# A change to a kernel

A Trainium2 kernel in raw Bass. Each change is traced through the code before it is run; then its result is given, and at the end why.

## The inputs

From the reference program:

~~~python
kernel_name = 'mk_gnn_resnorm_d4_gnn_r32_69cb88'
~~~

The reference program's inputs, by name, type and shape:

~~~text
x: float32 [3125, 128]
src: int32 [103125]
dst: int32 [103125]
edge_weight: float32 [103125]
L0_gnn_weight: float32 [128, 128]
L0_gnn_b: float32 [128]
L1_gnn_W: float32 [128, 128]
L1_gnn_att_src: float32 [4, 32]
L1_gnn_att_dst: float32 [4, 32]
L1_gnn_gat_bias: float32 [128]
L1_gnn_skip_W: float32 [128, 128]
L1_gnn_skip_b: float32 [128]
L1_gnn_ln_g: float32 [128]
L1_gnn_ln_b: float32 [128]
L2_gnn_Wq: float32 [128, 128]
L2_gnn_Wk: float32 [128, 128]
L2_gnn_Wv: float32 [128, 128]
L2_gnn_Wo: float32 [128, 128]
L3_gnn_w1_l: float32 [128, 256]
L3_gnn_w1_r: float32 [128, 256]
L3_gnn_b1: float32 [256]
L3_gnn_w2_l: float32 [256, 128]
L3_gnn_w2_r: float32 [256, 128]
L3_gnn_b2: float32 [128]
~~~

## The kernel

This version passes the check below. Parts that the changes do not touch are left out, as marked.

~~~python
from contextlib import ExitStack
import concourse.bass as bass
from concourse import mybir
F32 = mybir.dt.float32
BF16 = mybir.dt.bfloat16
I32 = mybir.dt.int32
I16 = mybir.dt.int16
ALU = mybir.AluOpType
ACT = mybir.ActivationFunctionType
AX_X = mybir.AxisListType.X
P = 128
N = 3125
D = 128
E = 103125
NT = -(-N // P)
NP = NT * P
REST = N - (NT - 1) * P
BANK = 512
CW = 400
NCW = NP // CW
HALF = NP // 2
HB = NCW // 2
UN = 5
HEADS = 4
PAIR = 64
C = D // HEADS
NCH = -(-E // P)
ECT = -(-NCH // P)
# ... lines 29 to 31 left out
WD = 3
# ... lines 33 to 35 left out
LW = 8
LAPS = 4 * (NP // (4 * WD * LW))
ROWS = LAPS * LW * WD
WT = -(-(LAPS * LW + 1) // P)
# ... lines 40 to 42 left out
RING = 2
# ... lines 44 to 46 left out
ROUNDING = 1.5 * 2 ** 23
BIG = 1.0e30
# ... lines 49 to 54 stand in the diff
        self.x = ins["x"]
        self.src = ins["src"]
        self.dst = ins["dst"]
# ... lines 58 to 63 left out
        self.L1_gnn_gat_bias = ins["L1_gnn_gat_bias"]
        self.L1_gnn_skip_W = ins["L1_gnn_skip_W"]
        self.L1_gnn_skip_b = ins["L1_gnn_skip_b"]
        self.L1_gnn_ln_g = ins["L1_gnn_ln_g"]
        self.L1_gnn_ln_b = ins["L1_gnn_ln_b"]
        self.L2_gnn_Wq = ins["L2_gnn_Wq"]
        self.L2_gnn_Wk = ins["L2_gnn_Wk"]
# ... lines 71 to 78 left out
class NormBuffers:
    def __init__(self, sb, layer):
        self.s6 = sb(f"{layer}_ln_s6", [P, NT, 6])
        self.mean = sb(f"{layer}_ln_mean", [P, NT])
        self.dif = sb(f"{layer}_ln_dif", [P, NT])
        self.var = sb(f"{layer}_ln_var", [P, NT])
        self.root = sb(f"{layer}_ln_root", [P, NT])
def edge_tables(nc, k):
    with ExitStack() as ctx:
        def sb(name, shape, dt=F32):
            return ctx.enter_context(nc.sbuf_tensor(name, shape, dt))
        def sem(name):
            return ctx.enter_context(nc.semaphore(name))
# ... lines 92 to 95 left out
        pair = sb("pair", [P, ECT, P, 2])
# ... lines 97 to 117 left out
        own = sb("own", [P, WT, 2 * P])
# ... lines 119 to 125 left out
        end = sb("end", [P, WT])
        crowd = sb("crowd", [P, WT])
        first = sb("first", [P, WT])
        more = sb("more", [P, WT])
        past = sb("past", [P, WT])
        before = sb("before", [P, WT])
        nought = sb("nought", [P, 2 * (NP - ROWS) * NP // P])
        ps = ctx.enter_context(nc.psum_tensor("ps_tab", [P, 8, BANK], F32))
# ... lines 134 to 141 left out
        block = ctx.enter_context(nc.Block())
# ... lines 143 to 219 left out
            def step(ins):
                count[0] += 1
                ins.then_inc(dve_done, 1)
                dve.wait_ge(dve_done, count[0])
# ... lines 224 to 367 left out
        def sb(name, shape, dt=F32):
            return ctx.enter_context(nc.sbuf_tensor(name, shape, dt))
        def sem(name):
            return ctx.enter_context(nc.semaphore(name))
# ... lines 372 to 375 left out
        ps = ctx.enter_context(nc.psum_tensor("bm_ps", [P, 8, BANK], F32))
        used, lows, made, copied, redo_step, redo_made, redo_used, redo_copied, redo_stored = map(
            sem, ("bm_used", "bm_lows", "bm_made", "bm_copied", "bm_redo_step", "bm_redo_made", "bm_redo_used",
                  "bm_redo_copied", "bm_redo_stored"))
        stored = [[sem(f"bm_stored{s}{h}") for h in range(2)] for s in range(2)]
        block = ctx.enter_context(nc.Block())
# ... lines 382 to 517 left out
def tile_columns(t, width=D, per_bank=4):
    return t // per_bank, (t % per_bank) * width
def flat(ps, columns=NP):
    return ps[:, :, :].rearrange("p b c -> p (b c)")[:, 0:columns]
def tiles_of(ps):
    return flat(ps).rearrange("p (t d) -> p t d", d=D)
def project(pe, ps, left, weights):
    for t in range(NT):
        b, c = tile_columns(t)
        for n, (lt, w) in enumerate(zip(left, weights)):
            last = pe.matmul(ps[:, b, c:c + D], lt[:, t * P:(t + 1) * P], w, start=n == 0, stop=True,
                             skip_group_check=n > 0)
    return last
def turn(pe, ps, nodes, ident):
    for t in range(NT):
        b, c = tile_columns(t)
        last = pe.transpose(ps[:, b, c:c + P], nodes[:, t, :], ident)
    return last
# ... lines 536 to 538 left out
        last = pe.transpose(ps[:, b, c:c + P], feats[:, t * P:(t + 1) * P], ident)
# ... lines 540 to 543 left out
class Chain:
    def __init__(self, eng, sem):
        self.eng, self.sem, self.n = eng, sem, 0
    def step(self, ins):
        self.n += 1
        ins.then_inc(self.sem, 1)
        self.eng.wait_ge(self.sem, self.n)
def normalise(dve, ch, b, src, dst, var_ready, root_ready, n):
    for t in range(NT):
        last = dve.bn_stats(b.s6[:, t, :], src[:, t, :])
# ... lines 554 to 565 left out
    wide = [P, SPLIT, D]
    src, dst = src[:, 0:SPLIT], dst[:, 0:SPLIT]
# ... lines 568 to 570 left out
def normalise_rest(act, b, src, dst, var_ready, root_ready, n):
    act.wait_ge(var_ready, 2 * n - 1)
    act.activation(b.root[:], b.var[:], ACT.Sqrt).then_inc(root_ready, 1)
    act.wait_ge(var_ready, 2 * n)
    for t in range(SPLIT, NT):
        last = act.activation(dst[:, t], src[:, t], ACT.Identity, scale=b.root[:, t:t + 1], bias=b.mean[:, t:t + 1])
    last.then_inc(root_ready, 1)
def load_rows(sp, tile, matrix, t):
    return sp.dma_start(tile.rearrange("p (t h l) -> p t h l", t=1, l=SL), matrix[:, bass.ds(t, 1)])
# ... lines 580 to 590 left out
def mean_over_edges(nc, k, name, nodes, out_t, inv_deg, load_inv):
    with ExitStack() as ctx:
        def sem(what):
            return ctx.enter_context(nc.semaphore(f"{name}_{what}"))
        ring = ctx.enter_context(nc.sbuf_tensor(f"{name}_ring", [P, UN, NP], F32))
        left = ctx.enter_context(nc.sbuf_tensor(f"{name}_left", [P, UN, D], F32))
        counts = ctx.enter_context(nc.sbuf_tensor(f"{name}_counts", [P, UN, NP], BF16))
        parts = ctx.enter_context(nc.sbuf_tensor(f"{name}_parts", [P, UN, PARTS, D], BF16))
        ps = ctx.enter_context(nc.psum_tensor(f"{name}_ps", [P, 8, BANK], F32))
        loaded = [sem(f"loaded{u}") for u in range(UN)]
# ... lines 601 to 604 left out
        block = ctx.enter_context(nc.Block())
# ... lines 606 to 612 left out
        def _(sp):
            load_tiles(sp, k.count_sr, ring, used, loaded)
            if load_inv:
                sp.dma_start(inv_deg[:], k.inv_deg_d.partition_broadcast(P)).then_inc(inv_in, 16)
        @block.gpsimd
        def _(pool):
            with pool.Fori(0, NT // UN) as lap:
                for u in range(UN):
# ... lines 621 to 624 left out
                    own = ring[:, u, bass.ds(t * P, P)]
# ... lines 626 to 650 left out
        def _(dve):
            def few():
                with dve.Fori(0, NT // UN) as lap:
                    for u in range(UN):
# ... lines 655 to 664 left out
                        dve.tensor_copy(counts[:, u, :], ring[:, u, :]).then_inc(rounded, 1)
# ... lines 666 to 668 left out
            dve.wait_ge(used, UN + NT)
            if load_inv:
# ... lines 671 to 677 stand in the diff
        def sem(name):
            return ctx.enter_context(nc.semaphore(name))
        TWO = 2
        WIDE = TWO * P
        SUPERS = -(-NT // TWO)
        LAST = SUPERS - 1
# ... lines 684 to 690 left out
        GROUPS = ((0, 12), (12, 20), (20, 25))
        PLACES = (((0, 0, 3), (1, 3, 3), (2, 6, 3), (7, 9, 3)), ((0, 12, 3), (1, 15, 3), (2, 18, 2)),
# ... lines 693 to 699 stand in the diff
        count_t = sb("gr_count_t", [P, NT, WIDE])
        r = sb("gr_r", [P, TWO, NP])
        wide_watt = sb("gr_wide_watt", [P, HEADS, P])
        e_flat = e[:].rearrange("p t c -> p (t c)")
        XT = e_flat[:, 0:NP]
        HT = e_flat[:, NP:2 * NP]
        agg = r[:, 0, :]
        T = r[:, 1, :].rearrange("p (t d) -> p t d", d=D)
        left = e_flat[:, 0:UN * D].rearrange("p (u d) -> p u d", d=D)
# ... lines 709 to 716 left out
        eps = sb("gr_eps", [P, 1])
        norm = NormBuffers(sb, "gcn")
# ... lines 719 to 724 left out
        node = sb("gr_node", [P, TWO, TWO * (C + 1)])
        ps = ctx.enter_context(nc.psum_tensor("gr_ps", [P, 8, BANK], F32))
        spread, rows_made, rows_kept = map(sem, ("gr_spread", "gr_rows_made", "gr_rows_kept"))
        gcn_in = [sem(f"gr_gcn_in{u}") for u in range(UN)]
        (weights_in, gcn_left, gcn_used, sums_by_act, sums_by_dve, layered, rectified, turned_h, normed, var_ready,
         root_ready, x_ready, x_turned, xt_out, headed, heads_out, watt_step, padded) = map(
            sem, ("gr_weights_in", "gr_gcn_left", "gr_gcn_used", "gr_sums_by_act", "gr_sums_by_dve", "gr_layered",
                  "gr_rectified", "gr_turned_h", "gr_normed", "gr_var", "gr_root", "gr_x_ready", "gr_x_turned",
                  "gr_xt_out", "gr_headed", "gr_heads_out", "gr_watt_step", "gr_padded"))
        loaded = [sem(f"gr_loaded{j}") for j in range(TWO)]
        (set_up, looped, masked, bests, small, ranged, turned, raised, weighed, summed, drained, joined, kept, turned_n,
         taken_n, stored, held, opened, levelled,
         held_sp) = map(
            sem, ("gr_set_up", "gr_looped", "gr_masked", "gr_bests", "gr_small", "gr_ranged", "gr_turned", "gr_raised",
# ... lines 739 to 744 stand in the diff
        def need(eng, what, value):
            if not isinstance(value, int) or value > 0:
                eng.wait_ge(what, value)
        def is_super(g, which):
            return isinstance(g, int) and g == which
        def width(g):
            return 1 if is_super(g, LAST) else TWO
# ... lines 752 to 763 left out
        def counts_done(g):
            return g * 5 + (2 * width(g) + 1)
        @block.sync
        def _(sp):
# ... lines 768 to 780 stand in the diff
                    for j in range(width(g + 1)):
                        load(g + 1, j)
# ... lines 783 to 790 stand in the diff
            for s, a in ((0, k.L1_gnn_att_src), (1, k.L1_gnn_att_dst)):
                sp.dma_start(att[:, s].rearrange("p h c -> p (h c)"), a.rearrange("h c -> (h c)").partition_broadcast(P)
                             ).then_inc(weights_in, 16)
            with sp.Fori(0, NT // UN) as lap:
# ... lines 795 to 807 stand in the diff
            pool.memset(eps[:], EPS_LN).then_inc(set_up, 1)
            pool.memset(heads[:], 1.0).then_inc(set_up, 1)
            with pool.Fori(0, NT // UN) as lap:
                for u in range(UN):
                    t = lap * UN + u
                    pool.wait_ge(gcn_used, t + 1)
                    pool.tensor_copy(left[:, u, :].unsqueeze(1), k.X[:, bass.ds(t, 1), :]).then_inc(gcn_left, 1)
            def super_tile(g):
                for j in range(width(g)):
                    pool.wait_ge(loaded[j], g * 16 + 16)
                    own = count[:, j, bass.ds((g * TWO + j) * P, P)]
# ... lines 819 to 828 left out
        def _(pe):
# ... lines 830 to 850 left out
            def turn_x(n):
                pe.wait_ge(x_ready, n + 1)
                for t in range(*GROUPS[n]):
                    b, c = tile_columns(t)
                    last = pe.transpose(ps[:, b, c:c + P], k.X[:, t, :], k.ident[:])
                last.then_inc(x_turned, 1)
# ... lines 857 to 997 left out
        def _(act):
# ... lines 999 to 1009 left out
            def take_counts(g, part):
# ... lines 1011 to 1016 left out
                for j in range(w if part < 2 else 1):
                    act.wait_ge(turned_n, g * 5 + (part * w + j + 1))
# ... lines 1019 to 1022 left out
                    else:
                        act.activation(count_t[:, 2 * CUT, 0:w * P], ps[:, 0, 0:w * P], ACT.Copy).then_inc(taken_n, 1)
            def drain(g, h):
                act.wait_ge(summed, g * HEADS + (h + 1))
                act.activation(out_t[:], ps[:, 7, 0:P], ACT.Copy).then_inc(drained, 1)
# ... lines 1028 to 1035 stand in the diff
                    before = h > 0 or not is_super(g, 0)
                    for i in range(PIECES):
                        power(g, h, i)
# ... lines 1039 to 1058 left out
            def deviate(n):
                tiles = slice(*GROUPS[n])
                act.wait_ge(var_ready, n + 1)
                act.activation(norm.root[:, tiles], norm.var[:, tiles], ACT.Sqrt, scale=1.0 / D, bias=eps[:]
                               ).then_inc(root_ready, 1)
            def take_x(n):
                first, end = GROUPS[n]
                act.wait_ge(x_turned, n + 1)
                act.activation(XT[:, first * P:end * P], flat(ps)[:, first * P:end * P], ACT.Copy).then_inc(xt_out, 1)
            def take_heads(n):
                act.wait_ge(headed, n + 1)
                for b, first, tiles in PLACES[n]:
                    own = slice(first, first + tiles)
# ... lines 1072 to 1111 left out
        def _(dve):
# ... lines 1113 to 1212 left out
            steps = Chain(dve, normed)
# ... lines 1214 to 1239 left out
            best(0, 1, 0)
            best(0, 1, 1)
# ... lines 1242 to 1345 stand in the diff
        def sem(name):
            return ctx.enter_context(nc.semaphore(name))
        RING = 4
        PIECES = ((4, 0, 4), (5, 4, 4), (6, 8, 4), (4, 12, 4), (5, 16, 4), (6, 20, 4), (4, 24, 1))
# ... lines 1350 to 1372 stand in the diff
                step(t, t % RING, t // RING)
        def exists(t, by):
# ... lines 1375 to 1401 stand in the diff
                halves = 1 if (first + n) * P <= HALF else 2
                pe.wait_ge(weighed, t * 2 + (2 * RING + halves))
# ... lines 1404 to 1407 left out
                last.then_inc(turned, 1)
# ... lines 1409 to 1418 left out
            def step(t, u, lap):
# ... lines 1420 to 1427 left out
                if exists(t, 2):
                    score(t + 2, u + 2, 0)
# ... lines 1430 to 1447 stand in the diff
                    half = p[:, u % 2, s * HALF:(s + 1) * HALF]
                    act.activation(half, half, ACT.Exp, scale=-1.0, bias=low[:, u % 2]).then_inc(raised, 1)
            def take(t, i):
                bank, first, n = PIECES[i]
                act.wait_ge(turned, t * NPIECE + (2 * NPIECE + i + 1))
                act.activation(pt[:, i, 0:n * P], ps[:, bank, 0:n * P], ACT.Copy).then_inc(taken, 1)
            def step(t, u, lap):
                for i in range(3):
                    take(t, i)
                if exists(t, 2):
                    mask(t + 2, (u + 2) % RING, lap + (u + 2) // RING)
                if exists(t, 1):
# ... lines 1460 to 1467 stand in the diff
        def _(dve):
# ... lines 1469 to 1474 stand in the diff
                if s == 0:
                    hold(dve, turned, t * NPIECE + NPIECE, held)
                dve.tensor_tensor_reduce(
                    out=p[:, u % 2, s * HALF:(s + 1) * HALF].rearrange("p (b c) -> p b c", c=CW), in0=ps[:, 0:HB, 0:CW],
                    in1=closed[:, u % 2, s * HALF:(s + 1) * HALF].rearrange("p (b c) -> p b c", c=CW),
                    scale=1.0, scalar=3.0e38, op0=ALU.add, op1=ALU.min, accum_out=low_u[:, u % 2, s:s + 1]
                    ).then_inc(bounds, 1)
            def bound(t, u):
                dve.wait_ge(bounds, t * 2 + 4)
                dve.tensor_tensor(low[:, u % 2], low_u[:, u % 2, 0:1], low_u[:, u % 2, 1:2], ALU.min
                                  ).then_inc(bounded, 1)
# ... lines 1486 to 1492 stand in the diff
                dve.wait_ge(weighed, t * 2 + (2 * RING + 2))
                dve.tensor_copy(z[:, bass.ds(t, 1), :], z_u[:, u % 2].unsqueeze(1))
# ... lines 1495 to 1501 stand in the diff
                    bound(t + 1, u + 1)
                    weigh(t + 1, u + 1, 0)
                    weigh(t + 1, u + 1, 1)
                if exists(t, 2):
                    lowest(t + 2, u + 2, 0)
# ... lines 1507 to 1512 stand in the diff
            bound(0, 0)
            weigh(0, 0, 0)
# ... lines 1515 to 1518 left out
            dve.wait_ge(kept, NT + 1)
def finish_attention(nc, k, acc_t, z, deg):
    with ExitStack() as ctx:
        def sb(name, shape, dt=F32):
            return ctx.enter_context(nc.sbuf_tensor(name, shape, dt))
        def sem(name):
            return ctx.enter_context(nc.semaphore(name))
# ... lines 1526 to 1529 left out
        inv = sb("fa_inv", [P, NT])
# ... lines 1531 to 1533 left out
        T = sb("fa_t", [P, NT, D])
        b = NormBuffers(sb, "att")
        ps = ctx.enter_context(nc.psum_tensor("fa_ps", [P, 8, BANK], F32))
        loaded, joined, copied, projected, chain, var_ready, root_ready, x_ready, x_turned = map(
# ... lines 1538 to 1541 left out
        block = ctx.enter_context(nc.Block())
        @block.sync
        def _(sp):
            sp.dma_start(wv[:], k.L2_gnn_Wv).then_inc(loaded, 16)
            sp.dma_start(wo[:], k.L2_gnn_Wo).then_inc(loaded, 16)
            sp.wait_ge(deg_copied, 1)
            sp.dma_start(k.inv_deg_d.rearrange("(t p) -> t p", p=P), inv_t[:]).then_inc(stored, 16)
            sp.wait_ge(stored, 16)
# ... lines 1550 to 1563 left out
        def _(act):
            for n, joint in enumerate((wv_t, wvo)):
                act.wait_ge(joined, n + 1)
                act.activation(joint[:], ps[:, n, 0:D], ACT.Copy).then_inc(copied, 1)
            normalise_rest(act, b, T, k.X, var_ready, root_ready, 1)
            act.wait_ge(x_turned, 1)
            act.activation(k.XT[:, 0:NP], flat(ps), ACT.Copy)
        @block.vector
        def _(dve):
            ch = Chain(dve, chain)
# ... lines 1574 to 1592 left out
        def sb(name, shape, dt=F32):
            return ctx.enter_context(nc.sbuf_tensor(name, shape, dt))
        def sem(name):
            return ctx.enter_context(nc.semaphore(name))
# ... lines 1597 to 1603 left out
        ps = ctx.enter_context(nc.psum_tensor("sh_ps", [P, 8, BANK], F32))
        loaded, made, hid, y_made, y_out, own_made = map(
            sem, ("sh_loaded", "sh_made", "sh_hid", "sh_y_made", "sh_y_out", "sh_own_made"))
        block = ctx.enter_context(nc.Block())
# ... lines 1608 to 1637 left out
        def _(dve):
            dve.wait_ge(y_made, 1)
            dve.tensor_copy(Y[:], tiles_of(ps)).then_inc(y_out, 1)
# ... lines 1641 to 1649 left out
def finish_sage(nc, k, agg, own_t):
    with ExitStack() as ctx:
        def sb(name, shape, dt=F32):
            return ctx.enter_context(nc.sbuf_tensor(name, shape, dt))
        def sem(name):
            return ctx.enter_context(nc.semaphore(name))
        T = sb("fs_t", [P, NT, D])
        b = NormBuffers(sb, "sage")
        ps = ctx.enter_context(nc.psum_tensor("fs_ps", [P, 8, BANK], F32))
        chain, z_ready, gated, turned, var_ready, root_ready, x_ready, stored = map(
            sem, ("fs_chain", "fs_z", "fs_gated", "fs_turned", "fs_var", "fs_root", "fs_x", "fs_stored"))
        block = ctx.enter_context(nc.Block())
        @block.vector
        def _(dve):
            ch = Chain(dve, chain)
            dve.tensor_tensor(agg[:], agg[:], own_t[:], ALU.add).then_inc(z_ready, 1)
            dve.wait_ge(turned, 1)
            ch.step(dve.tensor_tensor(T[:], tiles_of(ps), k.X[:], ALU.add))
            normalise(dve, ch, b, T[:], T[:], var_ready, root_ready, 1)
            dve.sem_inc(x_ready, 1)
        @block.scalar
        def _(act):
            act.wait_ge(z_ready, 1)
            act.activation(agg[:], agg[:], ACT.Sigmoid).then_inc(gated, 1)
            normalise_rest(act, b, T, T, var_ready, root_ready, 1)
        @block.tensor
        def _(pe):
            pe.wait_ge(gated, 1)
            turn_back(pe, ps, agg, k.ident[:]).then_inc(turned, 1)
        @block.sync
        def _(sp):
            sp.wait_ge(x_ready, 1)
            sp.dma_start(k.out[0:(NT - 1) * P, :].rearrange("(t p) d -> p t d", p=P), T[:, 0:NT - 1, :]
                         ).then_inc(stored, 16)
            sp.dma_start(k.out[(NT - 1) * P:N, :], T[0:REST, NT - 1, :]).then_inc(stored, 16)
            sp.wait_ge(stored, 32)
def clear_semaphores(nc):
    free = nc.free_semaphores
    assert len(free) == max(free) - min(free) + 1
    with nc.Block() as block:
        @block.gpsimd
        def _(pool):
            pool.sem_clear(range(min(free), max(free) + 1))
def program(nc, ins, out):
    k = Kernel(ins, out)
    def dram(name, shape, dt=F32):
        return nc.dram_tensor(name, shape, dt, kind="Internal").ap()
    k.pairs_d = dram("edge_pairs", (2 * NCH * P,))
    adj = dram("adjacency", (2 * NP * NP,))
    k.adj_w = adj[0:2 * ROWS * NP].rearrange("(w p c) -> p w c", p=KEYS, c=2 * SL)
    k.adj_rest = adj[2 * ROWS * NP:2 * NP * NP].rearrange("(p c) -> p c", p=P)
    by_part = adj.rearrange("(t p h v l) -> v p t h l", p=P, h=HI, v=2, l=SL)
# ... lines 1702 to 1708 stand in the diff
            return ctx.enter_context(nc.sbuf_tensor(name, shape, dt))
        k.X = sb("X", [P, NT, D])
        k.ident = sb("ident", [P, P])
        k.zeros = sb("zeros", [P, CW], BF16)
        with ExitStack() as edges:
            def esb(name, shape, dt=F32):
                return edges.enter_context(nc.sbuf_tensor(name, shape, dt))
            k.chunk_in = [ctx.enter_context(nc.semaphore(f"chunk_in{b}")) for b in range(BATCHES)]
            k.own_in = [ctx.enter_context(nc.semaphore(f"own_in{b}")) for b in range(BATCHES)]
# ... lines 1718 to 1725 left out
            k.low_grid = esb("low_grid", [P, SL, 2], I16)
            edge_tables(nc, k)
# ... lines 1728 to 1748 stand in the diff
            finish_sage(nc, k, agg, own_t)
_INS = ["x", "src", "dst", "edge_weight", "L0_gnn_weight", "L0_gnn_b", "L1_gnn_W", "L1_gnn_att_src",
        "L1_gnn_att_dst", "L1_gnn_gat_bias", "L1_gnn_skip_W", "L1_gnn_skip_b", "L1_gnn_ln_g", "L1_gnn_ln_b",
# ... lines 1752 to 1768 left out
~~~

## The check

Each version is built for the chip and then run in the instruction-level simulator with its race detector on. The run must end, and the outputs must be finite and agree with the reference within bounds. A version can fail by a data race, a semaphore race, a deadlock, NaN or inf, wrong values, a read of memory that it has not written, or a refusal by the build. The simulator fills memory that was never written with NaN and refuses most reads of bytes that still belong to an earlier tile.

## Change 1, to the kernel above

~~~diff
--- before.py
+++ after.py
@@ -49,6 +49,7 @@
 EXACT = 256
 EPS_LN = 1e-5
 SPLIT = 14
+FULL_NODES = (NT - 1) * (C + 1)
 class Kernel:
     def __init__(self, ins, out):
         self.out = out
@@ -671,7 +672,7 @@
                 dve.wait_ge(inv_in, 16)
             dve.tensor_tensor(out_t[:].rearrange("p (b c) -> p b c", c=CW), ps[:, :, 0:CW],
                               inv_deg[:].rearrange("p (b c) -> p b c", c=CW), ALU.mult)
-def gcn_gat_rows(nc, k, heads, cols, e):
+def gcn_gat_rows(nc, k, heads, cols, e, count):
     with ExitStack() as ctx:
         def sb(name, shape, dt=F32):
             return ctx.enter_context(nc.sbuf_tensor(name, shape, dt))
@@ -693,7 +694,6 @@
                   ((4, 20, 3), (5, 23, 2)))
         PER_BANK = BANK // P
         TURNS = NT // PER_BANK + 1
-        count = sb("gr_count", [P, TWO, NP])
         closed = sb("gr_closed", [P, TWO, NP], BF16)
         big = sb("gr_big", [P, 1])
         src_rows = sb("gr_src_rows", [P, HEADS, NP])
@@ -739,6 +739,7 @@
                   "gr_weighed", "gr_summed", "gr_drained", "gr_joined", "gr_kept", "gr_turned_n", "gr_taken_n",
                   "gr_stored", "gr_held", "gr_opened", "gr_levelled", "gr_held_sp"))
         node_stored = [sem(f"gr_node_stored{i}") for i in range(TWO)]
+        nodes_in, next_in = sem("gr_nodes_in"), sem("gr_next_in")
         block = ctx.enter_context(nc.Block())
         counts_out = k.count_sr.rearrange("(b p) c -> p b c", p=P)
         both = k.ident[0:ROWS, :].rearrange("p (q c) -> p q c", c=PAIR)[:, :, 0:C + 1]
@@ -768,13 +769,18 @@
             def load(g, j):
                 load_rows(sp, count[:, j, :], k.count_rs, g * TWO + j).then_inc(loaded[j], 16)
             def store_node(g, h):
-                n = width(g) * (C + 1)
+                n = TWO * (C + 1)
                 hold(sp, kept, g * HEADS + (h + 1), held_sp)
                 sp.dma_start(k.node_d[:, h, bass.ds(g * (TWO * (C + 1)), n)], node[:, h % TWO, 0:n]
                              ).then_inc(node_stored[h % TWO], 16)
             def super_tile(g):
                 if not is_super(g, 0):
                     store_node(g - 1, HEADS - 1)
+                if is_super(g, LAST):
+                    for i in range(TWO):
+                        sp.wait_ge(node_stored[i], LAST * TWO * 16)
+                    sp.dma_start(count[:, 1, 0:HEADS * FULL_NODES].rearrange("p (h c) -> p h c", h=HEADS), k.node_d
+                                 ).then_inc(nodes_in, 16)
                 hold(sp, turned_n, counts_done(g), held_sp)
                 hold(sp, masked, g * TWO + width(g), held_sp)
                 if not is_super(g, LAST):
@@ -783,8 +789,9 @@
                 hold(sp, taken_n, counts_done(g), held_sp)
                 w = width(g) * P
                 sp.dma_start(counts_out[:, :, bass.ds(g * WIDE, w)], count_t[:, :, 0:w]).then_inc(stored, 16)
-                for h in range(HEADS - 1):
-                    store_node(g, h)
+                if not is_super(g, LAST):
+                    for h in range(HEADS - 1):
+                        store_node(g, h)
             sp.dma_start(gcn_w[:], k.L0_gnn_weight).then_inc(weights_in, 16)
             sp.dma_start(gcn_bias[:], k.L0_gnn_b.rearrange("(p a) -> p a", a=1)).then_inc(weights_in, 16)
             sp.dma_start(mixing[:, 0:D], k.L1_gnn_W).then_inc(weights_in, 16)
@@ -795,13 +802,16 @@
                 for u in range(UN):
                     sp.wait_ge(gcn_used, lap * UN + (u + 1))
                     load_rows(sp, ring[u], k.weight_rs, lap * UN + u).then_inc(gcn_in[u], 16)
+            sp.dma_start(k.skip_w[:], k.L1_gnn_skip_W).then_inc(next_in, 16)
+            for n, v in enumerate((k.L1_gnn_gat_bias, k.L1_gnn_skip_b, k.L1_gnn_ln_g, k.L1_gnn_ln_b)):
+                sp.dma_start(k.vecs[:, n], v.partition_broadcast(P)).then_inc(next_in, 16)
+            for n, v in enumerate((k.L2_gnn_Wq, k.L2_gnn_Wk)):
+                sp.dma_start(k.wqk[:, n], v).then_inc(next_in, 16)
             load(0, 0)
             load(0, 1)
             each_super(sp, super_tile)
-            store_node(LAST, HEADS - 1)
             sp.wait_ge(stored, SUPERS * 16)
-            for i in range(TWO):
-                sp.wait_ge(node_stored[i], SUPERS * TWO * 16)
+            sp.wait_ge(nodes_in, 16)
         @block.gpsimd
         def _(pool):
             pool.memset(big[:], BIG).then_inc(set_up, 1)
@@ -1028,8 +1038,12 @@
             def keep(g, h):
                 w = width(g)
                 act.wait_ge(joined, g * HEADS + (h + 1))
-                need(act, node_stored[h % TWO], (g * TWO + h // TWO) * 16)
-                act.activation(node[:, h % TWO, 0:w * (C + 1)], ps[:, 6, 0:w * (C + 1)], ACT.Copy).then_inc(kept, 1)
+                if is_super(g, LAST):
+                    place = k.last_node[:, h, :]
+                else:
+                    need(act, node_stored[h % TWO], (g * TWO + h // TWO) * 16)
+                    place = node[:, h % TWO, :]
+                act.activation(place, ps[:, 6, 0:w * (C + 1)], ACT.Copy).then_inc(kept, 1)
             def super_tile(g):
                 for h in range(HEADS):
                     g0, h0 = (g, h - 1) if h else (g - 1, HEADS - 1)
@@ -1242,104 +1256,12 @@
             level(0, 0)
             each_super(dve, super_tile)
             weigh_rest(LAST, HEADS - 1)
-def finish_gat(nc, k):
-    with ExitStack() as ctx:
-        def sb(name, shape, dt=F32):
-            return ctx.enter_context(nc.sbuf_tensor(name, shape, dt))
-        def sem(name):
-            return ctx.enter_context(nc.semaphore(name))
-        XT = sb("fg_xt", [P, NP])
-        node = sb("fg_node", [P, HEADS, NT, C + 1])
-        inv = sb("fg_inv", [P, HEADS * NT])
-        T = sb("fg_t", [P, NT, D])
-        x_b = sb("fg_x_b", [P, NT, D])
-        w = sb("fg_w", [D, D])
-        vecs = sb("fg_vecs", [P, 4, D])
-        b = NormBuffers(sb, "gat")
-        ps = ctx.enter_context(nc.psum_tensor("fg_ps", [P, 8, BANK], F32))
-        loaded, turned, copied, projected, chain, var_ready, root_ready = map(
-            sem, ("fg_loaded", "fg_turned", "fg_copied", "fg_projected", "fg_chain", "fg_var", "fg_root"))
-        block = ctx.enter_context(nc.Block())
-        @block.sync
-        def _(sp):
-            sp.dma_start(node[:].rearrange("p h t c -> p h (t c)"), k.node_d).then_inc(loaded, 16)
-            sp.dma_start(w[:], k.L1_gnn_skip_W).then_inc(loaded, 16)
-            for n, v in enumerate((k.L1_gnn_gat_bias, k.L1_gnn_skip_b, k.L1_gnn_ln_g, k.L1_gnn_ln_b)):
-                sp.dma_start(vecs[:, n], v.partition_broadcast(P)).then_inc(loaded, 16)
-        @block.tensor
-        def _(pe):
-            turn(pe, ps, k.X, k.ident[:]).then_inc(turned, 1)
-            pe.wait_ge(copied, 1)
-            pe.wait_ge(loaded, 96)
-            project(pe, ps, [XT], [w[:]]).then_inc(projected, 1)
-        @block.scalar
-        def _(act):
-            act.wait_ge(turned, 1)
-            act.activation(XT[:], flat(ps), ACT.Copy).then_inc(copied, 1)
-            normalise_rest(act, b, T, T, var_ready, root_ready, 1)
-            normalise_rest(act, b, T, k.X, var_ready, root_ready, 2)
-        @block.vector
-        def _(dve):
-            ch = Chain(dve, chain)
-            wide = [P, NT, D]
-            dve.wait_ge(loaded, 96)
-            ch.step(dve.tensor_tensor(vecs[:, 0], vecs[:, 0], vecs[:, 1], ALU.add))
-            ch.step(dve.tensor_tensor(x_b[:], k.X[:], vecs[:, 3].unsqueeze(1).to_broadcast(wide), ALU.add))
-            by_head = node[:].rearrange("p h t c -> p (h t) c")
-            ch.step(dve.tensor_scalar(inv[:], by_head[:, :, C], 1e-16, None, ALU.add))
-            ch.step(dve.reciprocal(inv[:], inv[:]))
-            for h in range(HEADS):
-                ch.step(dve.tensor_tensor(T[:, :, h * C:(h + 1) * C], node[:, h, :, 0:C],
-                                          inv[:, h * NT:(h + 1) * NT].unsqueeze(2).to_broadcast([P, NT, C]), ALU.mult))
-            ch.step(dve.tensor_tensor(T[:], T[:], vecs[:, 0].unsqueeze(1).to_broadcast(wide), ALU.add))
-            dve.wait_ge(projected, 1)
-            ch.step(dve.tensor_tensor(T[:], T[:], tiles_of(ps), ALU.add))
-            normalise(dve, ch, b, T[:], T[:], var_ready, root_ready, 1)
-            ch.step(dve.tensor_tensor(T[:], T[:], vecs[:, 2].unsqueeze(1).to_broadcast(wide), ALU.mult))
-            ch.step(dve.tensor_tensor(T[:], T[:], x_b[:], ALU.add))
-            normalise(dve, ch, b, T[:], k.X[:], var_ready, root_ready, 2)
-def attention_project(nc, k, QN, KT):
-    with ExitStack() as ctx:
-        wq = ctx.enter_context(nc.sbuf_tensor("ap_wq", [D, D], F32))
-        wk = ctx.enter_context(nc.sbuf_tensor("ap_wk", [D, D], F32))
-        ps = ctx.enter_context(nc.psum_tensor("ap_ps", [P, 8, BANK], F32))
-        loaded = ctx.enter_context(nc.semaphore("ap_loaded"))
-        turned = ctx.enter_context(nc.semaphore("ap_turned"))
-        flipped = ctx.enter_context(nc.semaphore("ap_flipped"))
-        made = ctx.enter_context(nc.semaphore("ap_made"))
-        copied = ctx.enter_context(nc.semaphore("ap_copied"))
-        block = ctx.enter_context(nc.Block())
-        @block.sync
-        def _(sp):
-            sp.dma_start(wq[:], k.L2_gnn_Wq).then_inc(loaded, 16)
-            sp.dma_start(wk[:], k.L2_gnn_Wk).then_inc(loaded, 16)
-        @block.tensor
-        def _(pe):
-            turn(pe, ps, k.X, k.ident[:]).then_inc(turned, 1)
-            pe.wait_ge(flipped, 2)
-            pe.wait_ge(loaded, 32)
-            for n, w in enumerate((wq, wk)):
-                for b in range(NCW):
-                    if n:
-                        pe.wait_ge(copied, b + 1)
-                    pe.matmul(ps[:, b, 0:CW], w[:], k.XT[:, b * CW:(b + 1) * CW], start=True, stop=True
-                              ).then_inc(made, 1)
-        @block.scalar
-        def _(act):
-            act.wait_ge(turned, 1)
-            act.activation(k.XT[:, 0:4 * BANK], flat(ps)[:, 0:4 * BANK], ACT.Copy).then_inc(flipped, 1)
-            for b in range(NCW):
-                act.wait_ge(made, b + 1)
-                act.activation(QN[:, b * CW:(b + 1) * CW], ps[:, b, 0:CW], ACT.Copy, scale=-float(D) ** -0.5
-                               ).then_inc(copied, 1)
-        @block.vector
-        def _(dve):
-            dve.wait_ge(turned, 1)
-            dve.tensor_copy(k.XT[:, 4 * BANK:NP], flat(ps)[:, 4 * BANK:NP]).then_inc(flipped, 1)
-            for b in range(NCW):
-                dve.wait_ge(made, NCW + b + 1)
-                dve.tensor_copy(KT[:, b * CW:(b + 1) * CW], ps[:, b, 0:CW])
-def attend_rows(nc, k, QN, KT, acc_t, z, deg):
+            dve.wait_ge(next_in, 7 * 16)
+            dve.wait_ge(turned_n, counts_done(LAST))
+            dve.wait_ge(masked, LAST * TWO + 1)
+            dve.tensor_tensor(count[:, 0].rearrange("p (t d) -> p t d", d=D), k.X[:],
+                              k.vecs[:, 3].unsqueeze(1).to_broadcast([P, NT, D]), ALU.add)
+def attend_rows(nc, k, acc_t, z, deg, pair):
     with ExitStack() as ctx:
         def sb(name, shape, dt=F32):
             return ctx.enter_context(nc.sbuf_tensor(name, shape, dt))
@@ -1350,23 +1272,41 @@
         NPIECE = len(PIECES)
         FREE_AT = (0, 0, 0, 1, 2, 3, 4)
         LAPS = NT // RING - 1
-        counts = sb("ar_counts", [P, RING, NP])
+        GROUPS = ((0, 12), (12, 20), (20, 25))
+        CHUNKS = ((0, 1, 2), (3, 4, 5), (6, 7))
+        CHUNK_BANK = (0, 1, 2, 3, 4, 7, 5, 6)
+        QN = sb("ar_qn", [P, NP])
+        more = sb("ar_counts", [P, RING - 2, NP])
+        counts = [more[:, 0], more[:, 1], pair[:, 0], pair[:, 1]]
         left = sb("ar_left", [P, RING, P])
         closed = sb("ar_closed", [P, 2, NP], BF16)
         big = sb("ar_big", [P, 1])
+        eps = sb("ar_eps", [P, 1])
         p = sb("ar_p", [P, 2, NP])
         low_u = sb("ar_low_u", [P, 2, 2])
         low = sb("ar_low", [P, 2, 1])
         z_u = sb("ar_z_u", [P, 2, 2])
         pt = sb("ar_pt", [P, NPIECE, BANK])
+        wqk_t = sb("ar_wqk_t", [D, 2, D])
+        joint = sb("ar_joint", [D, D])
+        inv = sb("ar_inv", [P, HEADS, NT])
+        norm = NormBuffers(sb, "gat")
+        T = p[:, 0].rearrange("p (t d) -> p t d", d=D)
+        x_b = pair[:, 0].rearrange("p (t d) -> p t d", d=D)
+        node = pair[:, 1, 0:HEADS * FULL_NODES].rearrange("p (h t c) -> p h t c", h=HEADS, c=C + 1)
         ps = ctx.enter_context(nc.psum_tensor("ar_ps", [P, 8, BANK], F32))
         loaded = [sem(f"ar_loaded{u}") for u in range(RING)]
         (big_set, left_ready, masked, scored, bounds, bounded, raised, weighed, turned, taken, summed, kept,
          held) = map(sem, ("ar_big_set", "ar_left_ready", "ar_masked", "ar_scored", "ar_bounds", "ar_bounded",
                            "ar_raised", "ar_weighed", "ar_turned", "ar_taken", "ar_summed", "ar_kept", "ar_held"))
+        (w_turned, w_out, joined, joint_out, old_turned, old_out, projected, chain, nodes_used, x_b_used, var_ready,
+         root_ready, mean_ready, centred, x_ready, x_turned, xt_out, query_made, query_out) = map(
+            sem, ("ar_w_turned", "ar_w_out", "ar_joined", "ar_joint_out", "ar_old_turned", "ar_old_out", "ar_projected",
+                  "ar_chain", "ar_nodes_used", "ar_x_b_used", "ar_var", "ar_root", "ar_mean", "ar_centred", "ar_x_ready",
+                  "ar_x_turned", "ar_xt_out", "ar_query_made", "ar_query_out"))
         block = ctx.enter_context(nc.Block())
-        def each_tile_of(eng, step):
-            with eng.Fori(0, LAPS) as lap:
+        def each_tile_of(eng, step, first=0):
+            with eng.Fori(first, LAPS) as lap:
                 for u in range(RING):
                     step(lap * RING + u, u, lap)
             for t in range(LAPS * RING, NT):
@@ -1375,27 +1315,66 @@
             return not isinstance(t, int) or t + by < NT
         @block.sync
         def _(sp):
-            def load(t, u, lap):
-                sp.wait_ge(weighed, t * 2 + 2)
-                load_rows(sp, counts[:, u, :], k.count_rs, t).then_inc(loaded[u], 16)
-            each_tile_of(sp, load)
+            def load(t, u):
+                load_rows(sp, counts[u], k.count_rs, t).then_inc(loaded[u], 16)
+            load(0, 0)
+            load(1, 1)
+            sp.wait_ge(nodes_used, 1)
+            load(3, 3)
+            sp.wait_ge(x_b_used, len(GROUPS))
+            load(2, 2)
+            with sp.Fori(0, LAPS) as lap:
+                for u in range(RING):
+                    t = lap * RING + u
+                    sp.wait_ge(weighed, t * 2 + (2 * RING + 2))
+                    load(t + RING, u)
+            for t in range(LAPS * RING, NT - RING):
+                sp.wait_ge(weighed, t * 2 + (2 * RING + 2))
+                load(t + RING, t % RING)
         @block.gpsimd
         def _(pool):
             pool.memset(big[:], BIG).then_inc(big_set, 1)
+            pool.memset(eps[:], EPS_LN).then_inc(big_set, 1)
             def copy(t, u, lap):
                 pool.wait_ge(scored, t * 2 + 2)
                 pool.tensor_copy(left[:, u, :], QN[:, bass.ds(t * P, P)]).then_inc(left_ready, 1)
-            each_tile_of(pool, copy)
+            for t in range(RING):
+                pool.wait_ge(query_out, min(NCW, -(-(t + 1) * P // CW)))
+                copy(t, t, 0)
+            pool.wait_ge(query_out, NCW)
+            each_tile_of(pool, copy, 1)
         @block.tensor
         def _(pe):
             pe.sem_inc(scored, 2 * RING)
             pe.sem_inc(turned, 2 * NPIECE)
+            def turn_old(n):
+                for t in range(*GROUPS[n]):
+                    b, c = tile_columns(t)
+                    last = pe.transpose(ps[:, b, c:c + P], k.X[:, t, :], k.ident[:])
+                last.then_inc(old_turned, 1)
+            def skip(n):
+                pe.wait_ge(old_out, n + 1)
+                for t in range(*GROUPS[n]):
+                    b, c = tile_columns(t)
+                    last = pe.matmul(ps[:, b, c:c + D], k.XT[:, t * P:(t + 1) * P], k.skip_w[:], start=True, stop=True)
+                last.then_inc(projected, 1)
+            def turn_x(n):
+                pe.wait_ge(x_ready, n + 1)
+                for t in range(*GROUPS[n]):
+                    b, c = tile_columns(t)
+                    last = pe.transpose(ps[:, b, c:c + P], k.X[:, t, :], k.ident[:])
+                last.then_inc(x_turned, 1)
+            def queries(n):
+                pe.wait_ge(xt_out, n + 1)
+                for b in CHUNKS[n]:
+                    pe.matmul(ps[:, CHUNK_BANK[b], 0:CW], joint[:], k.XT[:, b * CW:(b + 1) * CW], start=True, stop=True
+                              ).then_inc(query_made, 1)
             def score(t, u, s):
                 pe.wait_ge(left_ready, t + 1)
                 pe.wait_ge(bounds, t * 2 + (s + 2))
                 for b in range(HB):
                     cols = slice(s * HALF + b * CW, s * HALF + (b + 1) * CW)
-                    last = pe.matmul(ps[:, b, 0:CW], left[:, u % RING, :], KT[:, cols], start=True, stop=True)
+                    last = pe.matmul(ps[:, b, 0:CW], left[:, u % RING, :], k.XT[:, cols], start=True, stop=True)
                 last.then_inc(scored, 1)
             def turn_piece(t, u, i):
                 bank, first, n = PIECES[i]
@@ -1430,18 +1409,36 @@
                 turn_piece(t, u, 6)
                 for i in range(3, NPIECE):
                     gather(t, i)
+            for n in range(2):
+                last = pe.transpose(ps[:, 7, n * D:(n + 1) * D], k.wqk[:, n], k.ident[:])
+            last.then_inc(w_turned, 1)
+            for n in range(len(GROUPS)):
+                turn_old(n)
+            pe.wait_ge(w_out, 1)
+            pe.matmul(ps[:, 7, 2 * D:3 * D], wqk_t[:, 0], wqk_t[:, 1], start=True, stop=True).then_inc(joined, 1)
+            for n in range(len(GROUPS)):
+                skip(n)
+            pe.wait_ge(joint_out, 1)
+            turn_x(0)
+            queries(0)
+            turn_x(1)
+            queries(1)
+            pe.wait_ge(query_out, 5)
             score(0, 0, 0)
+            turn_x(2)
+            queries(2)
             score(0, 0, 1)
             score(1, 1, 0)
+            pe.wait_ge(query_out, NCW)
             each_tile_of(pe, step)
         @block.scalar
         def _(act):
             act.sem_inc(taken, NPIECE)
-            act.wait_ge(big_set, 1)
             def mask(t, u, lap):
                 act.wait_ge(loaded[u], lap * 16 + 16)
-                act.wait_ge(bounds, t * 2 + 1)
-                act.activation(closed[:, u % 2], counts[:, u, :], ACT.Relu, scale=-BIG, bias=big[:]).then_inc(masked, 1)
+                if not isinstance(t, int) or t > 1:
+                    act.wait_ge(bounds, t * 2 + 1)
+                act.activation(closed[:, u % 2], counts[u], ACT.Relu, scale=-BIG, bias=big[:]).then_inc(masked, 1)
             def raise_halves(t, u):
                 act.wait_ge(bounded, t + 1)
                 for s in range(2):
@@ -1460,8 +1457,49 @@
                     raise_halves(t + 1, u + 1)
                 for i in range(3, NPIECE):
                     take(t, i)
+            def take_turned(n, turned_by, out):
+                first, end = GROUPS[n]
+                act.wait_ge(turned_by, n + 1)
+                act.activation(k.XT[:, first * P:end * P], flat(ps)[:, first * P:end * P], ACT.Copy).then_inc(out, 1)
+            def deviate(layer, n):
+                tiles = slice(*GROUPS[n])
+                act.wait_ge(var_ready, layer * len(GROUPS) + n + 1)
+                act.activation(norm.root[:, tiles], norm.var[:, tiles], ACT.Sqrt, scale=1.0 / D, bias=eps[:]
+                               ).then_inc(root_ready, 1)
+            def normalise_tiles(layer, n, dst, ready):
+                act.wait_ge(mean_ready, layer * len(GROUPS) + n + 1)
+                for t in range(*GROUPS[n]):
+                    last = act.activation(dst[:, t], T[:, t], ACT.Identity, scale=norm.root[:, t:t + 1],
+                                          bias=norm.mean[:, t:t + 1])
+                last.then_inc(ready, 1)
+            def take_queries(n):
+                for b in CHUNKS[n]:
+                    act.wait_ge(query_made, b + 1)
+                    act.activation(QN[:, b * CW:(b + 1) * CW], ps[:, CHUNK_BANK[b], 0:CW], ACT.Copy).then_inc(query_out, 1)
+            act.wait_ge(big_set, 2)
+            act.activation(low[:, 0], eps[:], ACT.Sqrt)
+            act.wait_ge(w_turned, 1)
+            act.activation(wqk_t[:].rearrange("p n d -> p (n d)"), ps[:, 7, 0:2 * D], ACT.Copy).then_inc(w_out, 1)
+            for n in range(len(GROUPS)):
+                take_turned(n, old_turned, old_out)
+            act.wait_ge(joined, 1)
+            act.activation(joint[:], ps[:, 7, 2 * D:3 * D], ACT.Copy, scale=-float(D) ** -0.5).then_inc(joint_out, 1)
             mask(0, 0, 0)
+            for n in range(len(GROUPS)):
+                deviate(0, n)
+                normalise_tiles(0, n, T, centred)
             mask(1, 1, 0)
+            deviate(1, 0)
+            normalise_tiles(1, 0, k.X, x_ready)
+            take_turned(0, x_turned, xt_out)
+            deviate(1, 1)
+            take_queries(0)
+            take_turned(1, x_turned, xt_out)
+            deviate(1, 2)
+            take_queries(1)
+            take_turned(2, x_turned, xt_out)
+            act.activation(low[:, 0], eps[:], ACT.Exp)
+            take_queries(2)
             raise_halves(0, 0)
             each_tile_of(act, step)
         @block.vector
@@ -1469,6 +1507,56 @@
             dve.sem_inc(bounds, 2)
             dve.sem_inc(weighed, 2 * RING)
             dve.sem_inc(kept, 1)
+            steps = Chain(dve, chain)
+            def begin_sums():
+                steps.step(dve.tensor_tensor(k.vecs[:, 0], k.vecs[:, 0], k.vecs[:, 1], ALU.add))
+                dve.tensor_scalar(inv[:, :, 0:NT - 1], node[:, :, :, C], 1e-16, None, ALU.add)
+                steps.step(dve.tensor_scalar(inv[:, :, NT - 1:NT], k.last_node[:, :, C:C + 1], 1e-16, None, ALU.add))
+                steps.step(dve.reciprocal(inv[:], inv[:]))
+                for h in range(HEADS):
+                    last = dve.tensor_tensor(T[:, 0:NT - 1, h * C:(h + 1) * C], node[:, h, :, 0:C],
+                                             inv[:, h, 0:NT - 1].unsqueeze(2).to_broadcast([P, NT - 1, C]), ALU.mult)
+                last.then_inc(nodes_used, 1)
+                steps.step(dve.tensor_tensor(T[:, NT - 1].rearrange("p (h c) -> p h c", c=C), k.last_node[:, :, 0:C],
+                                             inv[:, :, NT - 1:NT].to_broadcast([P, HEADS, C]), ALU.mult))
+                steps.step(dve.tensor_tensor(T, T, k.vecs[:, 0].unsqueeze(1).to_broadcast([P, NT, D]), ALU.add))
+            def add_skip(n):
+                own = slice(*GROUPS[n])
+                dve.wait_ge(projected, n + 1)
+                steps.step(dve.tensor_tensor(T[:, own], T[:, own], tiles_of(ps)[:, own], ALU.add))
+            def measure_norm(n):
+                first, end = GROUPS[n]
+                own = slice(first, end)
+                for t in range(first, end):
+                    last = dve.bn_stats(norm.s6[:, t, :], T[:, t, :])
+                steps.step(last)
+                dve.tensor_tensor(norm.mean[:, own], norm.s6[:, own, 1], norm.s6[:, own, 4], ALU.add)
+                dve.tensor_tensor(norm.dif[:, own], norm.s6[:, own, 1], norm.s6[:, own, 4], ALU.subtract)
+                steps.step(dve.tensor_tensor(norm.var[:, own], norm.s6[:, own, 2], norm.s6[:, own, 5], ALU.add))
+                steps.step(dve.scalar_tensor_tensor(norm.dif[:, own], norm.dif[:, own], D / 4.0, norm.dif[:, own], ALU.mult,
+                                                    ALU.mult))
+                dve.tensor_tensor(norm.var[:, own], norm.var[:, own], norm.dif[:, own], ALU.add).then_inc(var_ready, 1)
+            def centre(layer, n):
+                own = slice(*GROUPS[n])
+                dve.wait_ge(root_ready, layer * len(GROUPS) + n + 1)
+                steps.step(dve.reciprocal(norm.root[:, own], norm.root[:, own]))
+                dve.scalar_tensor_tensor(norm.mean[:, own], norm.mean[:, own], -0.5, norm.root[:, own], ALU.mult, ALU.mult
+                                         ).then_inc(mean_ready, 1)
+            def gain(n):
+                own = slice(*GROUPS[n])
+                wide = [P, GROUPS[n][1] - GROUPS[n][0], D]
+                dve.wait_ge(centred, n + 1)
+                steps.step(dve.tensor_tensor(T[:, own], T[:, own], k.vecs[:, 2].unsqueeze(1).to_broadcast(wide), ALU.mult))
+                steps.step(dve.tensor_tensor(T[:, own], T[:, own], x_b[:, own], ALU.add))
+                dve.sem_inc(x_b_used, 1)
+            def finish_norm(n):
+                first, end = GROUPS[n]
+                dve.wait_ge(mean_ready, len(GROUPS) + n + 1)
+                dve.wait_ge(x_ready, n)
+                for t in range(first, end):
+                    last = dve.tensor_scalar(k.X[:, t, :], T[:, t, :], norm.root[:, t:t + 1], norm.mean[:, t:t + 1],
+                                             ALU.mult, ALU.add)
+                last.then_inc(x_ready, 1)
             def lowest(t, u, s):
                 hold(dve, masked, t + 1, held)
                 hold(dve, scored, t * 2 + (2 * RING + s + 1), held)
@@ -1486,7 +1574,7 @@
             def weigh(t, u, s):
                 dve.wait_ge(raised, t * 2 + (s + 1))
                 half = slice(s * HALF, (s + 1) * HALF)
-                dve.tensor_tensor_reduce(out=p[:, u % 2, half], in0=p[:, u % 2, half], in1=counts[:, u % RING, half],
+                dve.tensor_tensor_reduce(out=p[:, u % 2, half], in0=p[:, u % 2, half], in1=counts[u % RING][:, half],
                                          scale=1.0, scalar=0.0, op0=ALU.mult, op1=ALU.add,
                                          accum_out=z_u[:, u % 2, s:s + 1]).then_inc(weighed, 1)
             def keep(t, u):
@@ -1495,7 +1583,7 @@
                 dve.wait_ge(summed, t + 1)
                 dve.tensor_copy(acc_t[:, bass.ds(t * P, P)], ps[:, 7, 0:P]).then_inc(kept, 1)
             def measure(t, u):
-                dve.tensor_reduce(deg[:, bass.ds(t, 1)], counts[:, u % RING, :], AX_X, ALU.add)
+                dve.tensor_reduce(deg[:, bass.ds(t, 1)], counts[u % RING], AX_X, ALU.add)
             def step(t, u, lap):
                 if exists(t, 1):
                     lowest(t + 1, u + 1, 1)
@@ -1507,6 +1595,27 @@
                 keep(t, u)
                 if exists(t, 2):
                     measure(t + 2, u + 2)
+            begin_sums()
+            add_skip(0)
+            measure_norm(0)
+            add_skip(1)
+            centre(0, 0)
+            measure_norm(1)
+            add_skip(2)
+            centre(0, 1)
+            measure_norm(2)
+            centre(0, 2)
+            gain(0)
+            measure_norm(0)
+            gain(1)
+            centre(1, 0)
+            measure_norm(1)
+            gain(2)
+            centre(1, 1)
+            finish_norm(1)
+            measure_norm(2)
+            centre(1, 2)
+            finish_norm(2)
             lowest(0, 0, 0)
             measure(0, 0)
             lowest(0, 0, 1)
@@ -1702,7 +1811,7 @@
     k.count_rs = by_part[0]
     k.weight_rs = by_part[1]
     k.count_sr = dram("count_by_source", (NP, NP))
-    k.node_d = dram("gat_node_sums", (P, HEADS, NT * (C + 1)))
+    k.node_d = dram("gat_node_sums", (P, HEADS, FULL_NODES))
     k.inv_deg_d = dram("inv_deg_d", (NP,))
     with ExitStack() as ctx:
         def sb(name, shape, dt=F32):
@@ -1728,21 +1837,23 @@
             build_matrices(nc, k)
         deg = sb("deg", [P, NT])
         k.many = sb("many", [1, 1], I32)
+        k.skip_w = sb("skip_w", [D, D])
+        k.vecs = sb("vecs", [P, 4, D])
+        k.wqk = sb("wqk", [D, 2, D])
+        k.last_node = sb("last_node", [P, HEADS, C + 1])
+        pair = sb("count_pair", [P, 2, NP])
         with (nc.sbuf_tensor("heads", [P, HEADS, NT, C + 1], F32) as heads,
               nc.sbuf_tensor("att_cols", [P, 3 * HEADS, NT], F32) as cols,
               nc.sbuf_tensor("exponentials", [P, NT, 2 * P], F32) as e):
-            gcn_gat_rows(nc, k, heads, cols, e)
-        finish_gat(nc, k)
+            gcn_gat_rows(nc, k, heads, cols, e, pair)
+        clear_semaphores(nc)
         k.XT = sb("XT", [P, NP])
-        clear_semaphores(nc)
-        with (nc.sbuf_tensor("QN", [P, NP], F32) as QN, nc.sbuf_tensor("KT", [P, NP], F32) as KT,
-              nc.sbuf_tensor("acc_t", [P, NP], F32) as acc_t, nc.sbuf_tensor("att_z", [P, NT, 2], F32) as z):
-            attention_project(nc, k, QN, KT)
-            attend_rows(nc, k, QN, KT, acc_t, z, deg)
+        with nc.sbuf_tensor("acc_t", [P, NP], F32) as acc_t, nc.sbuf_tensor("att_z", [P, NT, 2], F32) as z:
+            attend_rows(nc, k, acc_t, z, deg, pair)
             finish_attention(nc, k, acc_t, z, deg)
         clear_semaphores(nc)
-        with (nc.sbuf_tensor("inv_deg", [P, NP], F32) as inv_deg, nc.sbuf_tensor("Y", [P, NT, D], F32) as Y,
-              nc.sbuf_tensor("own_t", [P, NP], F32) as own_t, nc.sbuf_tensor("agg3", [P, NP], F32) as agg):
+        inv_deg, own_t = pair[:, 0], pair[:, 1]
+        with nc.sbuf_tensor("Y", [P, NT, D], F32) as Y, nc.sbuf_tensor("agg3", [P, NP], F32) as agg:
             mean_over_edges(nc, k, "sage1", k.X, agg, inv_deg, load_inv=True)
             sage_hidden(nc, k, agg, Y, own_t)
             mean_over_edges(nc, k, "sage2", Y, agg, inv_deg, load_inv=False)
~~~

### Trace

1. Hunks in order.
   - `FULL_NODES` = 24·33 = 792.
   - `gcn_gat_rows` takes `count` (`pair`) instead of allocating it.
   - New semaphores `nodes_in` and `next_in`.
   - SP: node stores only for full super tiles, node reload into `count[:, 1]`, seven early weight loads.
   - ACT `keep`: the last super tile goes to `k.last_node`.
   - DVE tail writes `count[:, 0]` = X + ln_b. `finish_gat` and `attention_project` are removed.
   - `attend_rows`: `T` in `p[:, 0]`, `x_b` and `node` in `pair`, PSUM banks 0–7, a new prologue on PE, ACT, DVE, Pool and SP, and `k.XT` as keys.
   - `program`: new persistent tiles; `inv_deg` and `own_t` live in `pair`.

2. Node stores. SUPERS = 13 and LAST = 12. Super tiles 0–11 store two heads per slot, so each `node_stored[i]` reaches 12·2·16 = 384, the value of `LAST * TWO * 16`. The last one, (11, 3), is issued by `store_node(g - 1, HEADS - 1)` just before that wait. Columns end at 11·66+66 = 792, and the reload is 4·792 = 3168 of 3200 columns.
   Does the reload overwrite `count[:, 1]` while it is in use? SP held `turned_n` ≥ 60 and `masked` ≥ 24 in super tile 11, the same holds that guarded loads of that slot, and at LAST `width` is 1, so no load or use of j=1 follows.
   `keep` at LAST writes 33 columns into `k.last_node[:, h, :]`, from ps columns 0:33. Closed by the shapes.

3. DVE tail. `next_in`: 1 + 4 + 2 DMAs = 112 = 7·16, the full total. `turned_n` ≥ 12·5+3 = 63 and `masked` ≥ 25 are the conditions under which SP used to refill `count[:, 0]`. The Pool access to `own` and the lines between are left out; the printed waits equal the refill guard. SP ends with `nodes_in`, so both halves of `pair` are filled when the block ends.

4. Space in `attend_rows`. The printed tiles (X, ident, zeros, the new persistent ones, `pair`, XT, acc_t, QN, `more`, `closed`, `p`, `pt` and small ones) come to about 166,000 bytes, below the roughly 208 KiB that the Trainium skill's SBUF page gives. In `gcn_gat_rows` growth is about 4.1 KB and its total cannot be formed, since lines are left out.

5. Loads in `attend_rows`. `load(3, 3)` waits `nodes_used`, incremented by the h=3 product, the last read of `node`. `load(2, 2)` waits `x_b_used` ≥ 3, after the third `gain`. In the loop, `weighed` ≥ 2t+10 guards tile t+4: the initial 8 plus 2(t+1) gives 2t+10. LAPS = 5 covers loads 4–23, and t = 20 loads tile 24. All match.

6. PSUM prologue. Groups use banks 0–2, 3–4, 5–6.
   - `skip(n)` waits `old_out` n+1, so ACT has read the transposes.
   - `turn_x(n)` waits `x_ready`, which follows DVE's `add_skip(n)`.
   - `queries(n)` waits `xt_out` n+1; chunks 3, 4, 5 go to banks 3, 4, 7, and bank 7 is free after `joint_out`.
   - `score(0, 0, 0)` writes banks 0–3 after `query_out` ≥ 5, when chunks 0–4 are out.
   - Steady turns into banks 4–6 follow `query_out` ≥ 8.
   
   Columns: chunks 0–2 need 1200 of 1536, chunks 3–5 need 2400 of 2560. No bank conflict.

7. Deadlock? DVE `centre(1, 1)` waits `root_ready` 5; ACT reaches that `deviate` after `take_turned(0, x_turned, ...)`, which needs PE `turn_x(0)`, which needs `x_ready` 1 from ACT's earlier `normalise_tiles(1, 0, ...)`. PE at `query_out` ≥ 5 needs ACT `take_queries(1)`, after `deviate(1, 2)`, which needs `var_ready` 6 from DVE and nothing from PE. `score(0, 0, 0)` needs `left_ready` 1, given at `query_out` ≥ 1. No cycle.

8. Arithmetic. `joint` = Wq·Wkᵀ with the scale −D^−0.5; `QN` = jointᵀ·Xᵀ; the score is QNᵀ·XT = X·joint·Xᵀ. That is the old product. The variance uses D/4·dif² over D, the mean −0.5·sum·root. Sound.

9. Shared tiles in the prologue. `T` is `p[:, 0]`; `lowest(0, 0, 0)` writes it after `finish_norm` waited `x_ready` ≥ 1, which covers ACT's reads of group 0. `x_ready` has two producers, but DVE's increment follows its wait for ACT's, so no semaphore race. `norm` slices alternate through `var_ready`, `root_ready`, `mean_ready` and `centred`.

10. One more shared tile: `low[:, 0]`, the target of two dummy activations. `act.activation(low[:, 0], eps[:], ACT.Sqrt)` comes first on ACT, and many later ACT increments reach DVE. The second is `act.activation(low[:, 0], eps[:], ACT.Exp)`, placed after `take_turned(2, x_turned, xt_out)` and before `take_queries(2)`, with no increment of its own.
    DVE's `bound(0, 0)` writes `low[:, u % 2]` = `low[:, 0]`. Is the Exp ordered before it?
    `bound(0, 0)` waits `bounds` ≥ 4, raised by DVE's own `lowest(0, 0, 0)` and `lowest(0, 0, 1)`. These hold `masked` ≥ 1 (ACT's early `mask(0, 0, 0)`) and `scored` ≥ 9 and 10.

11. Following `scored` 10 back: PE `score(0, 0, 1)` waits `left_ready` ≥ 1 (Pool, tile 0, `query_out` ≥ 1) and `bounds` ≥ 3, and in PE order comes after `queries(2)`, which waits `xt_out` ≥ 3. That increment is on ACT's third XT copy, just before the Exp. The first increment ACT gives after the Exp is `query_out` 7, in `take_queries(2)`. PE's wait for `query_out` 8 stands after `score(1, 1, 0)`, and Pool's waits for higher values serve later tiles; neither lies before `scored` 10.
    So no chain leads from the Exp to `bound(0, 0)`: two engines write the same [P, 1] bytes, unordered. The overview page of the Trainium skill says engines run in parallel and synchronise only through semaphores. If the Exp lands late, exp(1e-5) ≈ 1 replaces the bound that `raise_halves(0, 0)` reads as bias.

12. Could ACT's order close it? `raise_halves(0, 0)` is after the Exp on ACT and waits `bounded`, which orders the read against DVE's write, not the Exp against DVE's write. The suspicion stays open as a write-write race.

13. Forecast: counts, banks, waits and algebra elsewhere hold. The one fault is the unordered pair of writes to `low[:, 0]`, missing on every schedule as an ordering, though in time the Exp usually ends first. A race detector that works from ordering should report it; one that works from overlap might not.

Verdict before the run: it fails with a data race (chance of passing: 27 in 100).

### Result

The version failed with a data race.

~~~text
RaceCondition: Single-core race (core 0)
WRITE(ar_low) without proper synchronization with prior op WRITE(ar_low) which is Activation instruction #1881, but this WRITE is only synchronized with Activation instructions through #1880.
Prior Instruction I-7046 : ACT Activation out=[dt.float32@ar_low_set:[[2, 128], [1, 1]]] in=[dt.float32@ar_eps_set:[[1, 128], [1, 1]], 0, 1, 0] func=ActivationFunctionType.Exp 
Current Instruction I-7534 : DVE TensorTensor wait:S[ar_bounds]>=4 out=[dt.float32@ar_low_set:[[2, 128], [1, 1]]] in=[dt.float32@ar_low_u_set:[[4, 128], [1, 1]], dt.float32@ar_low_u_set+1:[[4, 128], [1, 1]]] op=AluOpType.min  update:S[ar_bounded]++1
~~~

## Trying a fix

Steps 10 to 12 found this: I-7046, Activation instruction #1881, is the Exp into `low[:, 0]`; I-7534 is the TensorTensor of `bound(0, 0)`, synchronized only through #1880. The discarded results need their own bytes, which removes the shared write wherever the activations stand; the Sqrt moves too.

~~~diff
--- before.py
+++ after.py
@@ -1283,4 +1283,5 @@
         big = sb("ar_big", [P, 1])
         eps = sb("ar_eps", [P, 1])
+        unread = sb("ar_unread", [P, 1])
         p = sb("ar_p", [P, 2, NP])
         low_u = sb("ar_low_u", [P, 2, 2])
@@ -1478,5 +1479,5 @@
                     act.activation(QN[:, b * CW:(b + 1) * CW], ps[:, CHUNK_BANK[b], 0:CW], ACT.Copy).then_inc(query_out, 1)
             act.wait_ge(big_set, 2)
-            act.activation(low[:, 0], eps[:], ACT.Sqrt)
+            act.activation(unread[:], eps[:], ACT.Sqrt)
             act.wait_ge(w_turned, 1)
             act.activation(wqk_t[:].rearrange("p n d -> p (n d)"), ps[:, 7, 0:2 * D], ACT.Copy).then_inc(w_out, 1)
@@ -1499,5 +1500,5 @@
             take_queries(1)
             take_turned(2, x_turned, xt_out)
-            act.activation(low[:, 0], eps[:], ACT.Exp)
+            act.activation(unread[:], eps[:], ACT.Exp)
             take_queries(2)
             raise_halves(0, 0)
~~~

Only ACT now writes `unread`, and nothing reads it, so `bound(0, 0)` has no foreign write to `low` before it. No semaphore count changes, and the tile adds 4 bytes per partition before padding, far inside the total of step 4. The remaining risk is a second fault after the point where the run stopped, in the steady loop or in the later use of `pair`; the printed waits there hold. Chance of passing: 88 in 100.

The patched version passed the check.

The run confirms that the race on `low` was the fault and that the patched version passes the check; it was not run on a chip. The patch cures the fault. It gives up 4 bytes per partition before padding and no overlap. Moving the Sqrt was not needed, since `w_out` comes after it, and no run tested that hunk alone. By the printed waits, placing the Exp between `take_queries(1)` and `take_turned(2, x_turned, xt_out)` should also order it before `bound(0, 0)`, through `xt_out` 3 and `scored` 10; that was not run.

## Why change 1 failed

The rule that decides the case is the one that step 11 takes from the overview page: engines are ordered only by semaphores. So an ACT write is ordered before a DVE write only if an increment on that ACT instruction or on a later one reaches DVE, directly or through other engines, before the DVE write. Before the change ACT only read `low`, as the bias in `raise_halves`, after `bounded`; `bound` was its only printed writer.

On a chip, not run: a late Exp would put about 1 in place of the bound that `raise_halves(0, 0)` reads. The skill's ScalarE page gives about 2.66 µs for a switch of table set, which could delay the Exp; whether it loses the race is not settled.

The trace in hindsight. The forecast was right. Steps 10 and 11 decided it, and they hold: `scored` 10 traces back to `xt_out` 3, and the Exp has no increment of its own before `query_out` 7. Recounted: 8+2 = 10, and chunks 0 to 5 give `query_out` 6 before it.

Step 13's "in time the Exp usually ends first" is a guess that no run shows. Step 3 rested in part on left-out lines for the other reads of `count[:, 0]`, and step 4 left the `gcn_gat_rows` total unformed. The patched version keeps those parts, so the check accepts them; it also settles for the check the doubts on banks, deadlock and arithmetic in steps 5 to 9.

To carry over. When a dummy activation is added to force a table load, check that nothing still needs the value its output overwrites, and that every other read or write of those bytes, on ACT or on another engine, is ordered with it. For an access on another engine, either ACT waits for that access before the dummy, or an increment on the dummy, on a later ACT compute instruction, or on or behind an explicit ACT drain reaches that engine before its access; for an access on ACT itself, a wait for the earlier of the two or an explicit ACT drain between them serves.
